# Layer 0 sign tiles shared with GpSimd, interleaved with its adjacency loads, and a rewritten running count of VectorE sign tiles

A Trainium2 kernel in raw Bass, reviewed for correctness before it was run.

## The reference

~~~python
import numpy as np
import jax
import jax.numpy as jnp
def _softmax(x, axis=-1):
    return jax.nn.softmax(x, axis=axis)
def _gelu(x):
    return jax.nn.gelu(x, approximate=True)
def _silu(x):
    return jax.nn.silu(x)
def _sigmoid(x):
    return jax.nn.sigmoid(x)
def _layernorm(x, axis=-1, eps=1e-5):
    m = jnp.mean(x, axis=axis, keepdims=True)
    v = jnp.var(x, axis=axis, keepdims=True)
    return (x - m) / jnp.sqrt(v + eps)
def _scatter_add(tgt, idx, src, axis=0):
    return tgt.at[idx].add(src)
def _segment_sum(src, seg, n):
    return jax.ops.segment_sum(src, seg, n)
kernel_name = 'mk_adj_preln_d2_adj_64_abb032'
def setup_inputs(seed: int = 0):
    np.random.seed(seed)
    _w = jnp.asarray
    def _rec_inputs():
        import jax
        import jax.numpy as jnp
        _gk = jax.random.key(seed)
        x = -0.006082 + 1.001 * jax.random.normal(jax.random.fold_in(_gk, 1), (8192, 64), jnp.float32)
        _a = jax.random.bernoulli(jax.random.fold_in(_gk, 2), 0.000976562, (8192, 8192))
        _a = jnp.logical_or(_a, jnp.swapaxes(_a, -1, -2))
        _a = jnp.logical_or(_a, jnp.eye(8192, dtype=bool))
        adj = _a.astype(jnp.int32)
        return x, adj
    x, adj = _rec_inputs()
    def _L0_gnn_setup():
        import jax, jax.numpy as jnp
        import numpy as np
        ALPHA = 0.2
        NEG_INF = -9000000000000000.0
        key = jax.random.key(seed)
        k1, k2, k3, k4 = jax.random.split(key, 4)
        N, F_IN, F_OUT = (1024, 64, 64)
        h = jax.random.normal(k1, (N, F_IN), dtype=jnp.float32)
        adj = jax.random.randint(k2, (N, N), 0, 2, dtype=jnp.int32)
        lim_W = 1.414 * np.sqrt(6.0 / (F_IN + F_OUT))
        W = jax.random.uniform(k3, (F_IN, F_OUT), minval=-lim_W, maxval=lim_W, dtype=jnp.float32)
        lim_a = 1.414 * np.sqrt(6.0 / (2 * F_OUT + 1))
        a = jax.random.uniform(k4, (2 * F_OUT, 1), minval=-lim_a, maxval=lim_a, dtype=jnp.float32)
        return {'h': h, 'adj': adj, 'W': W, 'a': a}
    _L0_gnn_all = _L0_gnn_setup()
    _L0_gnn_in = {k: v for k, v in _L0_gnn_all.items() if k in ('W', 'a', )}
    del _L0_gnn_all
    def _L1_gnn_setup():
        import jax, jax.numpy as jnp
        import numpy as np
        N = 8192
        F_IN = 64
        F_OUT = 64
        ALPHA = 0.2
        NEG_INF = -9000000000000000.0
        key = jax.random.key(seed)
        k1, k2, k3, k4 = jax.random.split(key, 4)
        h = jax.random.normal(k1, (N, F_IN), dtype=jnp.float32)
        adj = jax.random.randint(k2, (N, N), 0, 2, dtype=jnp.int32)
        W = jax.random.normal(k3, (F_OUT, F_IN), dtype=jnp.float32) * (1.0 / np.sqrt(F_IN))
        a = jax.random.normal(k4, (2 * F_OUT,), dtype=jnp.float32) * (1.0 / np.sqrt(2 * F_OUT))
        return {'h': h, 'adj': adj, 'W': W, 'a': a}
    _L1_gnn_all = _L1_gnn_setup()
    _L1_gnn_in = {k: v for k, v in _L1_gnn_all.items() if k in ('W', 'a', )}
    del _L1_gnn_all
    return {
        "x": x,
        "adj": adj,
        "L0_gnn_W": _L0_gnn_in["W"],
        "L0_gnn_a": _L0_gnn_in["a"],
        "L1_gnn_W": _L1_gnn_in["W"],
        "L1_gnn_a": _L1_gnn_in["a"],
    }
def reference(x, adj, L0_gnn_W, L0_gnn_a, L1_gnn_W, L1_gnn_a):
    import jax
    import jax.numpy as jnp
    def _L0_gnn_ref(h, adj, W, a):
        import jax, jax.numpy as jnp
        import numpy as np
        ALPHA = 0.2
        NEG_INF = -9000000000000000.0
        F_OUT = W.shape[1]
        Wh = h @ W
        a1, a2 = (a[:F_OUT, 0], a[F_OUT:, 0])
        e = (Wh @ a1)[:, None] + (Wh @ a2)[None, :]
        e = jax.nn.leaky_relu(e, negative_slope=ALPHA)
        scores = jnp.where(adj > 0, e, jnp.float32(NEG_INF))
        attention = jax.nn.softmax(scores, axis=1)
        h_prime = attention @ Wh
        return jax.nn.elu(h_prime)
    def _L1_gnn_ref(h, adj, W, a):
        import jax, jax.numpy as jnp
        import numpy as np
        N = 8192
        F_IN = 64
        F_OUT = 64
        ALPHA = 0.2
        NEG_INF = -9000000000000000.0
        Wh = h @ W.T
        a1, a2 = (a[:F_OUT], a[F_OUT:])
        src = Wh @ a1
        dst = Wh @ a2
        e = jax.nn.leaky_relu(src[:, None] + dst[None, :], negative_slope=ALPHA)
        scores = jnp.where(adj > 0, e, NEG_INF)
        attention = jax.nn.softmax(scores, axis=1)
        h_prime = attention @ Wh
        return jax.nn.elu(h_prime)
    h = jnp.maximum(_layernorm(x, axis=-1), 0.0)
    x = x + _L0_gnn_ref(h, adj, L0_gnn_W, L0_gnn_a)
    h = jnp.maximum(_layernorm(x, axis=-1), 0.0)
    x = x + _L1_gnn_ref(h, adj, L1_gnn_W, L1_gnn_a)
    return x
_drawn_inputs = setup_inputs
def setup_inputs(seed=0):
    import zlib
    import numpy as np
    out = dict(_drawn_inputs(seed))
    spreads = {}
    factors = {}
    for name, (base, spread) in spreads.items():
        noise = np.random.default_rng([zlib.crc32(name.encode()), seed]).standard_normal(out[name].shape)
        drawn = base * np.exp(spread * noise) if base else spread * noise
        out[name] = jnp.asarray(drawn.astype(out[name].dtype))
    for name, factor in factors.items():
        out[name] = (out[name] * factor).astype(out[name].dtype)
    return out
~~~

## The kernel before

This version passed the check below.

Parts that the change does not touch are left out, as marked.

~~~python
from contextlib import ExitStack
import numpy as np
import concourse.bass as bass
from concourse import mybir
ALU = mybir.AluOpType
ACT = mybir.ActivationFunctionType
AX = mybir.AxisListType
F32 = mybir.dt.float32
BF16 = mybir.dt.bfloat16
FP16 = mybir.dt.float16
FP8 = mybir.dt.float8e4
I32 = mybir.dt.int32
U16 = mybir.dt.uint16
U8 = mybir.dt.uint8
P = 128
LEAK = 0.2
EPS = 1e-5
BITS = 16
MARK = 0x40
MARKS = 0x4040
STEEP = 1e20
SPREAD = 12.0
TALL = 16.0
SEED = 2.0 ** -80
FAR = 1e30
ABOVE = 1.0001
def gat2_kernel(nc, x, adj, w0, a0, w1, a1, out):
    N, F = x.shape
    TILES = N // P
    GT = 4
    GROUP = GT * P
    GROUPS = N // GROUP
    GTS = (4, 8)
    LGROUPS = tuple(TILES // gt for gt in GTS)
    CTS = (8, 4)
    CHUNKS = tuple(TILES // ct for ct in CTS)
    UTS = (32, 16)
    UNPACKED = 2
    CPU = 4
    BLOCK = CTS[0] * GTS[0] * P
    LAYER = (0, LGROUPS[0] * CHUNKS[0])
    WPT = P // BITS
    LW = 1024
    LT = LW // P
    STEPS = N // LW
    GSTEPS = GT * STEPS
    PACE = GSTEPS // CHUNKS[0]
    AHEAD = 6 * PACE
    NAT = 8
    STAGES = 8
    OWN_BANKS = 2
    H = F + 1
    PARTS = 2
    PIECE = PARTS * H
    COLS = (0, PIECE, 2 * PIECE, 3 * PIECE)
    TOP = 2.0 ** 14
    QT = TILES // 4
    QB = QT // GT
    SB = 8
    SPLITS = TILES // SB
    TOG = 4
    EARLY = 3
    SPANS = (((0, 4),), ((0, EARLY), (EARLY, 4)))
    TURN = (0, 4)
    PROJ = (2, 6)
    ALL = 2 * GSTEPS
    FINISH = 6
    assert GSTEPS == 2 * GROUPS and NAT == 8 and AHEAD == 24 and STAGES == 8
    assert all(c % TOG == 0 and u == CPU * ct and BLOCK == ct * gt * P
               for c, u, ct, gt in zip(CHUNKS, UTS, CTS, GTS))
    def steps_at(c, limit):
        return [s for s in range(AHEAD + c * PACE, AHEAD + (c + 1) * PACE) if s < limit]
    def words_at(c, limit):
        done = [s + 1 for s in range(AHEAD + (c - 2) * PACE, AHEAD + (c - 1) * PACE) if (s + 1) % STEPS == 0]
        return [d // STEPS - 1 for d in done if d <= limit]
    def own_tiles(L, g, c):
        if L == 1:
            return int(c % 4 != 3 and not (isinstance(g, int) and g == 0 and c < 4))
        return int(c % 2 == 1 or (isinstance(g, int) and g >= GROUPS - 2))
    def own_up_to(L, g, c):
        here = sum(own_tiles(L, g, k) for k in range(c + 1))
        usual = sum(own_tiles(0, 0, k) for k in range(CHUNKS[0]))
        before_last = (GROUPS - 2) * usual
        if L == 1:
            start = before_last + 2 * CHUNKS[0]
            if isinstance(g, int) and g == 0:
                return start + here
            first, each = [sum(own_tiles(1, h, k) for k in range(CHUNKS[1])) for h in range(2)]
            return (g - 1) * each + (start + first + here)
        if isinstance(g, int) and g >= GROUPS - 2:
            return before_last + (g - (GROUPS - 2)) * CHUNKS[0] + here
        return g * usual + here
    def chunk(L, g, c):
        return g * CHUNKS[L] + (LAYER[L] + c)
    def where(L, r, e, side):
        if L == 0:
            return r, e
        q = 2 * r + e
        early = q < 3 * OWN_BANKS
        return q // 3 + (6 if early and side else 0), q % 3
    def last_in_bank(L, r, side):
        bank = where(L, r, 1, side)[0]
        return max(k for k in range(GTS[L]) if bank in (where(L, k, 0, side)[0], where(L, k, 1, side)[0]))
    with ExitStack() as ctx:
        def sb(name, shape, dt):
            return ctx.enter_context(nc.sbuf_tensor(name, shape, dt))
        def sem(name):
            return ctx.enter_context(nc.semaphore(name))
        x1 = nc.dram_tensor("x1_scratch", (N, F), F32)
        s_dram = nc.dram_tensor("s_scratch", (2, N), F32)
        d_dram = nc.dram_tensor("d_scratch", (2, N), F32)
        y_general = nc.dram_tensor("y_general", (2, N, F), F32)
        psum = ctx.enter_context(nc.psum_tensor("psum", [P, 8, 512], F32))
        words = sb("words", [P, TILES, N // BITS], U16)
        parts = (sb("parts_d", [P, TILES, PARTS, H], FP16),
                 sb("parts_g", [P, TILES, PARTS, H], FP16))
        work = sb("work", [P, UNPACKED * CPU * BLOCK], U8)
        toggle = sb("toggle", [P, TOG * BLOCK], U8)
        stream = sb("stream", [P, STAGES + NAT, LW], BF16)
        stage = stream[:, 0:STAGES, :]
        natural = stream[:, STAGES:STAGES + NAT, :]
        s_row0 = sb("s_row", [P, 2, GROUP], F32)
        sums0 = sb("sums", [P, GT, 2 * PARTS, H], F32)
        total0 = sb("total", [P, GT, H], F32)
        x_tile0 = sb("x_tile", [P, GT, F], F32)
        y_tile0 = sb("y_tile", [P, GT, F], F32)
        hneg0 = sb("hneg", [P, GT, F], F32)
        th0 = sb("th", [P, GT, F], F32)
        ex0 = sb("ex", [P, GT, F], F32)
        tmp0 = sb("tmp", [P, GT, F], F32)
        rden0 = sb("rden", [P, GT, 1], F32)
        rden1 = sb("rden1", [P, GTS[1], 1], F32)
        ident = sb("ident", [P, P], F32)
# ... lines 134 to 159 left out
        shift = sb("shift", [P, 4], F32)
        minus_d = sb("minus_d", [P, TILES], F32)
        bits = [work.rearrange("p (s j i) -> p s j i", s=UNPACKED, j=ut) for ut in UTS]
        tog = [toggle.rearrange("p (s j i) -> p s j i", s=TOG, j=ct) for ct in CTS]
        stage_f = stream.rearrange("p s w -> p (s w)").bitcast(F32)
        big = GTS[1]
# ... lines 166 to 202 left out
        LC = 8
        vlow = toggle[:, :].bitcast(F32).rearrange("p (c j) -> p c j", j=LW)
        vhigh = work_f[:, TILES * F:2 * TILES * F].rearrange("p (c j) -> p c j", j=LW)
        scores = [vlow[:, c, :] if c < LC // 2 else vhigh[:, c - LC // 2, :] for c in range(LC)]
        nat = natural.rearrange("p s w -> p (s w)").bitcast(U8)
        adj_chunk = nat[:, 0:4 * LW].bitcast(I32)
# ... lines 209 to 235 left out
        wh_mm = sem("wh_mm")
        s_turn = sem("s_turn")
        s_copied = sem("s_copied")
        s_stored = sem("s_stored")
        factors = sem("factors")
        wh_free = sem("wh_free")
        wsq_ready = sem("wsq_ready")
        wnorm_mm = sem("wnorm_mm")
        wnorm_ready = sem("wnorm_ready")
        tall_ready = sem("tall_ready")
        dmax_part = sem("dmax_part")
        dmax_ready = sem("dmax_ready")
        exp_in = sem("exp_in")
        exp_ready = sem("exp_ready")
        whmean_mm = sem("whmean_mm")
        seed_step = sem("seed_step")
        seed_ready = sem("seed_ready")
        scaled = [sem("scaled_dve"), sem("scaled_pool")]
        hi_ready = [sem("hi_dve"), sem("hi_pool")]
        parts_ready = [sem("parts_dve"), sem("parts_pool")]
        stage_in = [sem(f"stage_in{s}") for s in range(STAGES)]
        conv = sem("conv")
        packed = sem("packed")
        stored = sem("stored")
        row_in = sem("row_in")
        sign_ready = sem("sign_ready")
        signs_dve = sem("signs_dve")
        chunk_used = sem("chunk_used")
        unpacked = sem("unpacked")
        anded = sem("anded")
        masks_ready = sem("masks_ready")
        bank_done = sem("bank_done")
        bank_free = sem("bank_free")
        sums_free = sem("sums_free")
        neg_ready = sem("neg_ready")
        tanh_ready = sem("tanh_ready")
        finish_step = sem("finish_step")
        y_ready = sem("y_ready")
        xt_in = sem("xt_in")
        y_stored = sem("y_stored")
        tail_act = sem("tail_act")
        tail_dve = sem("tail_dve")
        tail_step = sem("tail_step")
        tail_neg = sem("tail_neg")
        tail_tanh = sem("tail_tanh")
        tail_y = sem("tail_y")
        def pair(name):
            return [sem(f"{name}_{l}") for l in range(2)]
        unsafe_ready = sem("unsafe_ready")
        gen_d_turn = pair("gen_d_turn")
        gen_d_copied = pair("gen_d_copied")
        gen_d_stored = pair("gen_d_stored")
        gen_x_in = pair("gen_x_in")
        gen_in = pair("gen_in")
        gen_masked = pair("gen_masked")
# ... lines 291 to 301 left out
        LAST = LGROUPS[1] - 1
        TAIL = GTS[1] // 2
        TAIL_ACT = [q for q in range(2 * GTS[1]) if q // 3 % 2 == 0]
        TAIL_DVE = [q for q in range(2 * GTS[1]) if q // 3 % 2 == 1]
        def tail_sums(q):
            return sums_of[1][:, q // 2, PARTS * (q % 2):PARTS * (q % 2 + 1), :].rearrange("p k h -> p (k h)")
        def tail_factor(q):
            return uv[:, q % 2, LAST * GTS[1] + q // 2:LAST * GTS[1] + q // 2 + 1]
        def tail_row_done(eng, r):
            last = last_in_bank(1, r, 1)
            if last < GTS[1] - 1:
                eng.wait_ge(bank_done, LAST * (GTS[1] - 1) + (LGROUPS[0] * (GTS[0] - 1) + last + 1))
            else:
                eng.wait_ge(chunk_used, chunk(1, LAST, CHUNKS[1] - 1) + (TOG + 1))
        def when_unsafe(eng, L, body):
            eng.wait_ge(unsafe_ready, L + 1)
            flag_value = eng.value_load(unsafe[0:1, L:L + 1], min_val=0, max_val=2)
            with eng.If(flag_value > 0):
                body()
        def settled(eng):
            eng.sem_inc(apart, 1)
        adj_t = adj.rearrange("(r p) (l w) -> r p l w", p=P, w=LW)
# ... lines 324 to 327 left out
        def _(sp):
# ... lines 329 to 341 left out
            def move(L, g):
# ... lines 343 to 348 left out
                settled(sp)
                sp.dma_start(x_tiles[L][:, :, :], src[:, bass.ds(g * gt, gt), :]).then_inc(xt_in, 16)
                sp.wait_ge(y_ready, gg + 1)
                settled(sp)
                sp.dma_start(dst[:, bass.ds(g * gt, gt), :], y_tiles[L][:, :, :]).then_inc(y_stored, 16)
                sp.wait_ge(y_stored, (gg + 1) * 16)
                settled(sp)
            def load_row(L, g):
                gg = g + L * LGROUPS[0]
                rows = GTS[L] * P
                if not (isinstance(g, int) and g + L == 0):
                    sp.wait_ge(row_in, gg * 16)
                into = s_rows[L]
                sp.dma_start(into[:, g % 2, :] if isinstance(g, int) else into[:, bass.ds(g % 2, 1), :].rearrange("p o i -> p (o i)"),
                             s_dram[L:L + 1, bass.ds(g * rows, rows)].to_broadcast((P, rows))).then_inc(row_in, 16)
            def general(L):
                sp.wait_ge(gen_d_copied[L], 1)
# ... lines 366 to 394 left out
            with sp.Fori(2, GROUPS) as g:
                sp.wait_ge(masks_ready, (g - 1) * CHUNKS[0])
                settled(sp)
                load_row(0, g)
# ... lines 399 to 410 left out
            with sp.Fori(2, LGROUPS[1]) as g:
                sp.wait_ge(masks_ready, (g - 1) * CHUNKS[1] + LAYER[1])
                settled(sp)
                load_row(1, g)
                move(1, g - 2)
            move(1, LGROUPS[1] - 2)
            sp.wait_ge(finish_step, (LGROUPS[0] + LAST) * FINISH)
            sp.dma_start(x_tiles[1][:, :, :], src_of[1].rearrange("(t p) f -> p t f", p=P)[:, LAST * GTS[1]:TILES, :]
                         ).then_inc(xt_in, 16)
            for h in range(2):
                t0 = LAST * GTS[1] + h * TAIL
                sp.wait_ge(tail_y, h + 1)
                sp.dma_start(dst_of[1].rearrange("(t p) f -> p t f", p=P)[:, t0:t0 + TAIL, :],
                             y_tiles[1][:, h * TAIL:(h + 1) * TAIL, :]).then_inc(y_stored, 16)
            sp.wait_ge(y_stored, (LGROUPS[0] + LAST + 2) * 16)
            when_unsafe(sp, 1, lambda: replace(1, 0, 4, 1))
        @block.scalar
        def _(act):
            act.sem_inc(stored, 2)
            act.sem_inc(bank_free, GT)
            def store_words(g, k):
                r = g * GT + k
                act.wait_ge(packed, (r + 1) * STEPS + NAT)
                settled(act)
                nc.scalar.copy(words[:, :, bass.ds(r * WPT, WPT)],
                               psum[:, 4 + k % 2, 0:TILES * WPT].rearrange("p (t w) -> p t w", t=TILES)
                               ).then_inc(stored, 1)
            def square_of(L, q):
                act.wait_ge(centred, 4 * L + q + 1)
                if L == 1 and q >= 2:
                    act.wait_ge(var_sums, 4 * L + q - 1)
                nc.scalar.activation(square[L][q], xall[L][:, q * QT:(q + 1) * QT, :], ACT.Square
# ... lines 443 to 448 left out
            def rectify(L, b0, b1):
                for b in range(b0, b1):
                    act.wait_ge(turned, L * GROUPS + b + 1)
                    nc.scalar.activation(ht[:, b % 2, :], psum[:, TURN[L] + b % 2, 0:2 * P], ACT.Relu
                                         ).then_inc(ht_ready, 1)
                    if L == 0 and b % 8 == 7:
                        store_words(0, b // 8)
            def prepare(L):
# ... lines 457 to 464 left out
                def round_off(i):
                    for k in range(2):
                        for e in range(2):
                            act.wait_ge(scaled[e], i * 2 + (L * SPLITS + k + 1))
                            settled(act)
                            nc.scalar.copy(parts[e][:, bass.ds((i * 2 + k) * SB, SB), 0, 0:F],
                                           rest[:, e, k, :, :]).then_inc(hi_ready[e], 1)
                if L == 0:
                    store_words(0, 2)
                    for i in range(SPLITS // 2):
                        round_off(i)
                        if i > 0:
                            store_words(0, i + 2)
                else:
                    with act.Fori(0, SPLITS // 2) as i:
                        round_off(i)
            def general(L):
                act.wait_ge(gen_d_turn[L], 1)
                nc.scalar.copy(d_turned, psum[0:TILES, TURN[L] + 1, 0:P]).then_inc(gen_d_copied[L], 1)
                with act.Fori(0, TILES) as r:
                    for c in range(LC):
                        act.wait_ge(gen_scores[L], r * LC + (c + 1))
                        settled(act)
                        nc.scalar.activation(scores[c], scores[c], ACT.Exp, bias=minus_max).then_inc(gen_probs[L], 1)
                    for c in range(LC):
                        act.wait_ge(gen_turned[L], r * LC + (c + 1))
                        act.wait_ge(gen_mm[L], r * LC + (c + 1))
                        settled(act)
                        nc.scalar.copy(probs_t, psum[:, 0:2, :].rearrange("p b (t i) -> p (b t) i", i=P)
                                       ).then_inc(gen_lhs[L], 1)
                    act.wait_ge(gen_neg[L], r + 1)
                    settled(act)
                    nc.scalar.activation(th0[:, 0, :], hneg0[:, 0, :], ACT.Tanh, scale=0.5).then_inc(gen_tanh[L], 1)
                act.wait_ge(gen_y[L], TILES)
            def signs(L, g, c):
                n = chunk(L, g, c)
                act.wait_ge(chunk_used, n + 1)
                row = (s_rows[L][:, g % 2, :] if isinstance(g, int)
                       else s_rows[L][:, bass.ds(g % 2, 1), :].rearrange("p o i -> p (o i)"))
                settled(act)
                for j in range(CTS[L] - own_tiles(L, g, c)):
                    t = c * CTS[L] + j
                    ins = nc.scalar.activation(tog[L][:, c % TOG, j, :], row, ACT.Relu,
                                               scale=STEEP, bias=steep_d[:, t:t + 1])
                ins.then_inc(sign_ready, 1)
            def take_sums(L, g, side):
                gt = GTS[L]
                act.wait_ge(sums_free, g + (L * LGROUPS[0] + 1))
                for r in range(gt):
                    last = last_in_bank(L, r, side)
                    if last < gt - 1:
                        act.wait_ge(bank_done, g * (gt - 1) + (L * LGROUPS[0] * (GTS[0] - 1) + last + 1))
                    else:
                        act.wait_ge(chunk_used, chunk(L, g, CHUNKS[L] - 1) + (TOG + 1))
                    settled(act)
                    for e in range(2):
                        bank, third = where(L, r, e, side)
                        ins = nc.scalar.activation(sums_of[L][:, r, PARTS * e:PARTS * (e + 1), :].rearrange("p k h -> p (k h)"),
                                                   psum[:, bank, COLS[third]:COLS[third + 1]], ACT.Copy,
                                                   scale=uv[:, e, bass.ds(g * GTS[L] + r, 1)])
                    ins.then_inc(bank_free, 1)
            def tanh(L, g):
                act.wait_ge(neg_ready, g + (L * LGROUPS[0] + 1))
                settled(act)
                nc.scalar.activation(th_of[L][:, :, :], hneg_of[L][:, :, :], ACT.Tanh, scale=0.5)
                nc.scalar.activation(ex_of[L][:, :, :], hneg_of[L][:, :, :], ACT.Exp).then_inc(tanh_ready, 1)
            def group(L, g, limit, first, side=0):
                act.wait_ge(row_in, (g + (L * LGROUPS[0] + 1)) * 16)
                for c in range(CHUNKS[L]):
                    signs(L, g, c)
                    if L == 0:
                        for k in words_at(c, limit):
                            store_words(g + 1, k)
                    if not first:
                        if L == 0 and c == 1:
                            take_sums(0, g - 1, 0)
                        if L == 0 and c == 5:
                            tanh(0, g - 1)
                        if L == 1 and c == 2:
                            take_sums(1, g - 1, 1 - side)
                        if L == 1 and c == 13:
                            tanh(1, g - 1)
            act.wait_ge(const_dve, 2)
# ... lines 548 to 554 left out
            group(0, 0, ALL, True)
            with act.Fori(1, GROUPS - 2) as g:
                group(0, g, ALL, False)
            group(0, GROUPS - 2, GSTEPS, False)
# ... lines 559 to 571 left out
            group(1, 0, 0, True)
            with act.Fori(0, LGROUPS[1] // 2 - 1) as h:
                group(1, h * 2 + 1, 0, False, 1)
                group(1, h * 2 + 2, 0, False, 0)
            group(1, LGROUPS[1] - 1, 0, False, 1)
            act.wait_ge(sums_free, LAST + (LGROUPS[0] + 1))
            for q in TAIL_ACT:
                tail_row_done(act, q // 2)
                bank, third = where(1, q // 2, q % 2, 1)
                nc.scalar.activation(tail_sums(q), psum[:, bank, COLS[third]:COLS[third + 1]], ACT.Copy,
                                     scale=tail_factor(q)).then_inc(tail_act, 1)
            for h in range(2):
                rows = slice(h * TAIL, (h + 1) * TAIL)
                act.wait_ge(tail_neg, h + 1)
                nc.scalar.activation(th_of[1][:, rows, :], hneg_of[1][:, rows, :], ACT.Tanh, scale=0.5)
                nc.scalar.activation(ex_of[1][:, rows, :], hneg_of[1][:, rows, :], ACT.Exp).then_inc(tail_tanh, 1)
        @block.gpsimd
        def _(pool):
            nc.gpsimd.memset(ident[:, :], 0.0).then_inc(const_pool, 1)
            pool.wait_ge(const_pool, 1)
            nc.gpsimd.affine_select(out=ident[:, :], in_=ident[:, :], compare_op=ALU.not_equal, fill=1.0, base=0,
                                    pattern=[[-1, P]], channel_multiplier=1).then_inc(const_pool, 1)
            def load_adj(row_tile, first_step, steps=range(STEPS)):
                for s in steps:
                    slot = s % STAGES
                    pool.wait_ge(conv, first_step + (s + 1))
                    pool.dma_start(stage[:, slot, :], adj_t[bass.ds(row_tile, 1), :, s, :].rearrange("r p w -> (r p) w")
                                 ).then_inc(stage_in[slot], 16)
            def reduce_tops(L):
                pool.wait_ge(dmax_part, L + 1)
                nc.gpsimd.partition_all_reduce(top[:, :], tops[:, :], P,
                                               bass.bass_isa.ReduceOp.max).then_inc(dmax_ready, 1)
            pool.wait_ge(x_in[2], 16)
            for r in range(GT - 1):
                load_adj(r, r * STEPS)
            load_adj(GT - 1, (GT - 1) * STEPS, range(0, STEPS // 2))
            reduce_tops(0)
            load_adj(GT - 1, (GT - 1) * STEPS, range(STEPS // 2, STEPS))
            with pool.Fori(GT, TILES) as r:
                load_adj(r, r * STEPS)
            reduce_tops(1)
        @block.vector
        def _(dve):
            dve.sem_inc(conv, STAGES)
            dve.sem_inc(wh_free, 2)
            dve.sem_inc(parts_ready[0], 2)
            dve.sem_inc(parts_ready[1], 2)
            dve.sem_inc(sums_free, 1)
            links = [0]
            def link(ins):
                links[0] += 1
                ins.then_inc(chain, 1)
                dve.wait_ge(chain, links[0])
            def constants():
                nc.vector.memset(ones[:, :], 1.0)
                nc.vector.memset(waug[:, :, :, :], 0.0)
                nc.vector.memset(ones_w[:, :], 1.0)
                nc.vector.memset(seed[:, F:H], SEED)
                nc.vector.memset(seed_w[:, :], 0.0).then_inc(const_dve, 1)
                by_bit = power.rearrange("p (b w e) -> p b w e", b=8, w=WPT)
                for b in range(8):
                    for e in range(2):
                        ins = nc.vector.memset(by_bit[:, b, :, e], float(2 ** (b + 8 * e)))
                link(ins)
                dve.wait_ge(const_pool, 2)
                link(nc.vector.tensor_tensor(hot, ident[:, :], power, ALU.mult))
                link(nc.vector.tensor_reduce(packing_sum, hot.rearrange("p (b w e) -> p w b e", b=8, w=WPT), AX.XY,
                                             ALU.add))
# ... lines 640 to 649 left out
            def convert(eights, s):
                dve.wait_ge(stage_in[s % STAGES], (eights + (s // STAGES + 1)) * 16)
                dve.wait_ge(packed, eights * 8 + (s + 1))
                nc.vector.tensor_scalar(natural[:, s % NAT, :], stage[:, s % STAGES, :], 0.0, None,
                                        ALU.is_gt).then_inc(conv, 1)
            def centre(L, q):
                t = slice(q * QT, (q + 1) * QT)
# ... lines 657 to 693 left out
            def prepare(L):
                dve.wait_ge(wh_free, 2 + (L + 1) * GROUPS)
                link(nc.vector.tensor_scalar(minus_d[:, :], sd[:, :, 1], -1.0, None, ALU.mult))
                nc.vector.tensor_reduce(tops[:, 0:1], sd[:, :, 1], AX.X, ALU.max)
                nc.vector.tensor_reduce(tops[:, 1:2], minus_d[:, :], AX.X, ALU.max).then_inc(dmax_part, 1)
                if L == 0:
                    for s in range(20, 28):
# ... lines 701 to 778 left out
            GEN_STEPS = 5 * LC + 6 + 3 * LC + LC + 2 + 7
            HALF = LC // 2
            def general(L):
                dve.sem_inc(gen_masked[L], 1)
                with dve.Fori(0, TILES) as r:
# ... lines 784 to 790 left out
                    for half, region in enumerate((vlow, vhigh)):
# ... lines 792 to 802 left out
                        done[0] += 5 * (HALF - 1)
                    link(nc.vector.tensor_copy(s_cur, sd[:, bass.ds(r, 1), 0]))
                    link(nc.vector.tensor_reduce(row_max, chunk_max, AX.X, ALU.max))
                    link(nc.vector.tensor_tensor(row_max, row_max, s_cur, ALU.add))
# ... lines 807 to 809 left out
                    for half, region in enumerate((vlow, vhigh)):
                        settled(dve)
                        with dve.Fori(0, HALF) as c:
                            score = quarter_of(region, c)
                            link(nc.vector.tensor_scalar(score, score, s_cur, None, ALU.add), c * 3)
# ... lines 815 to 818 left out
                    for half, region in enumerate((vlow, vhigh)):
                        settled(dve)
                        with dve.Fori(0, HALF) as c:
                            dve.wait_ge(gen_probs[L], r * LC + (c + half * HALF + 1))
                            link(nc.vector.tensor_reduce(chunk_sum[:, bass.ds(c + half * HALF, 1)], quarter_of(region, c),
                                                         AX.X, ALU.add), c)
                        done[0] += HALF - 1
# ... lines 826 to 840 left out
            def unpack(L, g, u):
                n = chunk(L, g, (u - 1) * CPU)
                if not (isinstance(g, int) and n <= 0):
                    dve.wait_ge(chunk_used, n + TOG)
                gt, ut = GTS[L], UTS[L]
                half = CPU * BLOCK
                w = words[:, u * ut:(u + 1) * ut, bass.ds(g * (gt * WPT), gt * WPT)].rearrange(
                    "p t (k m) -> p t k m", k=gt)
                b_out = work[:, (u % UNPACKED) * half:(u % UNPACKED + 1) * half].bitcast(U16).rearrange(
                    "p (t k b m) -> p t k b m", t=ut, k=gt, b=8)
                for b in range(8):
                    up = 6 - b
                    ins = nc.vector.tensor_scalar(
                        b_out[:, :, :, b, :], w, abs(up), MARKS,
                        ALU.logical_shift_left if up >= 0 else ALU.logical_shift_right, ALU.bitwise_and)
                ins.then_inc(unpacked, 1)
            def own_signs(L, g, c):
                dve.wait_ge(chunk_used, chunk(L, g, c) + 1)
                dve.wait_ge(row_in, (g + (L * LGROUPS[0] + 1)) * 16)
                row = (s_rows[L][:, g % 2, :] if isinstance(g, int)
                       else s_rows[L][:, bass.ds(g % 2, 1), :].rearrange("p o i -> p (o i)"))
                for j in range(CTS[L] - own_tiles(L, g, c), CTS[L]):
                    t = c * CTS[L] + j
                    ins = nc.vector.tensor_scalar(tog[L][:, c % TOG, j, :], row, minus_d[:, t:t + 1], float(MARK),
                                                  ALU.is_gt, ALU.mult)
                ins.then_inc(signs_dve, 1)
            def masks(L, g, c, between):
                n = chunk(L, g, c)
                edge = bits[L][:, (c // CPU) % UNPACKED, (c % CPU) * CTS[L]:(c % CPU + 1) * CTS[L], :].rearrange(
                    "p j i -> p (j i)").bitcast(I32)
                pos = tog[L][:, c % TOG, :, :].rearrange("p j i -> p (j i)").bitcast(I32)
                if own_tiles(L, g, c):
                    if c == 0:
                        own_signs(L, g, 0)
                    dve.wait_ge(signs_dve, own_up_to(L, g, c))
                between(0)
                dve.wait_ge(sign_ready, n + 1)
                if c % CPU == 0:
                    dve.wait_ge(unpacked, g * (CHUNKS[L] // CPU) + ((LAYER[L] + c) // CPU + 1))
                nc.vector.tensor_tensor(pos, edge, pos, ALU.bitwise_and).then_inc(anded, 1)
                between(1)
                if c + 1 < CHUNKS[L] and own_tiles(L, g, c + 1):
                    own_signs(L, g, c + 1)
                dve.wait_ge(anded, n + 1)
                nc.vector.tensor_tensor(edge, edge, pos, ALU.bitwise_xor).then_inc(masks_ready, 1)
                between(2)
            def finish(L, g, step):
                gg = g + L * LGROUPS[0]
                gt = GTS[L]
                before = gg * FINISH
                parts4, sum1, inv, h, hn = sums_of[L], total_of[L], rden_of[L], tmp_of[L], hneg_of[L]
                if step == 0:
                    dve.wait_ge(bank_free, g * gt + (L * TILES + gt + GT))
                    nc.vector.tensor_tensor(parts4[:, :, 0:2, :], parts4[:, :, 0:2, :], parts4[:, :, 2:4, :],
                                            ALU.add).then_inc(finish_step, 1)
                if step == 1:
                    dve.wait_ge(finish_step, before + 1)
                    nc.vector.tensor_tensor(sum1[:, :, :], parts4[:, :, 0, :], parts4[:, :, 1, :],
                                            ALU.add).then_inc(finish_step, 1)
                if step == 2:
                    dve.wait_ge(finish_step, before + 2)
                    dve.sem_inc(sums_free, 1)
                    nc.vector.reciprocal(inv[:, :, :], sum1[:, :, F:H]).then_inc(finish_step, 1)
                if step == 3:
                    dve.wait_ge(finish_step, before + 3)
                    nc.vector.tensor_tensor(h[:, :, :], sum1[:, :, 0:F], inv[:, :, :].to_broadcast((P, gt, F)),
                                            ALU.mult).then_inc(finish_step, 1)
                if step == 4:
                    dve.wait_ge(finish_step, before + 4)
                    nc.vector.tensor_scalar(hn[:, :, :], h[:, :, :], 0.0, None, ALU.min).then_inc(neg_ready, 1)
                if step == 5:
# ... lines 912 to 918 left out
                if step == 7:
                    dve.wait_ge(finish_step, before + FINISH)
                    if not (isinstance(g, int) and gg == 0):
                        dve.wait_ge(y_stored, gg * 16)
                    nc.vector.tensor_tensor(y_tiles[L][:, :, :], hn[:, :, :], h[:, :, :], ALU.add).then_inc(y_ready, 1)
# ... lines 924 to 931 left out
            def tail(h, step):
# ... lines 933 to 940 left out
                if step == 0:
                    dve.wait_ge(tail_act, sum(q // GTS[1] <= h for q in TAIL_ACT))
                    dve.wait_ge(tail_dve, sum(q // GTS[1] <= h for q in TAIL_DVE))
                    counts(nc.vector.tensor_tensor(parts4[:, :, 0:2, :], parts4[:, :, 0:2, :], parts4[:, :, 2:4, :], ALU.add))
                if step == 1:
# ... lines 946 to 956 left out
                if step == 5:
                    dve.wait_ge(xt_in, (LGROUPS[0] + LGROUPS[1]) * 16)
                    counts(nc.vector.scalar_tensor_tensor(ht1, ht1, 0.0, x_tiles[1][:, rows, :], ALU.max, ALU.add))
                if step == 6:
# ... lines 961 to 963 left out
                if step == 7:
                    wait_step(6)
                    dve.wait_ge(y_stored, (LGROUPS[0] + LAST) * 16)
                    nc.vector.tensor_tensor(y_tiles[1][:, rows, :], hn, ht1, ALU.add).then_inc(tail_y, 1)
            def finish_between(L, g, c, k):
# ... lines 969 to 977 left out
                elif k == 1:
# ... lines 979 to 984 left out
                    if c == 15:
                        finish(1, g, 7)
            def group(L, g, limit, first):
                if L == 0:
                    dve.wait_ge(stored, g * GT + (GT + 2))
                for c in range(CHUNKS[L]):
                    if c % CPU == 0:
# ... lines 992 to 1044 left out
            with dve.Fori(1, LGROUPS[1]) as g:
                group(1, g, 0, False)
            dve.wait_ge(sums_free, LAST + (LGROUPS[0] + 1))
            tail_rows(0)
            for step in range(2):
# ... lines 1050 to 1060 left out
        def _(pe):
# ... lines 1062 to 1077 left out
            def pack(g, s):
# ... lines 1079 to 1081 left out
                if s % STEPS == 0:
                    pe.wait_ge(stored, g * GT + k + 1)
                settled(pe)
                for j in range(LT):
# ... lines 1086 to 1154 left out
            def seed_bank(L, g, r, side):
                for e in range(2):
                    bank, third = where(L, r, e, side)
                    if third == 0:
# ... lines 1159 to 1162 left out
                        else:
                            back = 2 if bank < OWN_BANKS or bank >= 6 else 1
                            pe.wait_ge(bank_free, g * GTS[1] + (TILES + GT - back * GTS[1] + last + 1))
                            width = COLS[min(3, 2 * GTS[1] - 3 * (bank if bank < 6 else bank - 6))]
                        nc.tensor.matmul(psum[:, bank, 0:width], ones_w[:, :], seed_w[:, 0:width],
                                         start=True, stop=False, skip_group_check=True)
            def group(L, g, limit, side=0):
                for c in range(CHUNKS[L]):
# ... lines 1171 to 1176 left out
                    for r in range(GTS[L]):
# ... lines 1178 to 1188 left out
                        if c == CHUNKS[L] - 1 and r < GTS[L] - 1:
                            ins.then_inc(bank_done, 1)
                    ins.then_inc(chunk_used, 1)
                    if L == 0:
                        for s in steps_at(c, limit)[2:]:
# ... lines 1194 to 1211 left out
_INS = ["x", "adj", "L0_gnn_W", "L0_gnn_a", "L1_gnn_W", "L1_gnn_a"]
def kernel(**inputs):
# ... lines 1214 to 1218 left out
    for name in _INS:
        a = np.ascontiguousarray(inputs[name])
        arrays[f"in_{name}_dram"] = a
        args.append(nc.dram_tensor(f"in_{name}_dram", a.shape, _mybir.dt.from_np(a.dtype), kind="ExternalInput").ap())
    args.append(nc.dram_tensor("out_dram", inputs["x"].shape, _mybir.dt.float32, kind="ExternalOutput").ap())
# ... lines 1224 to 1227 left out
~~~

## The change

In layer 0 each chunk needs eight sign tiles. This version hands the last tile of every even chunk to GpSimd, so ScalarE always computes seven and VectorE takes one tile in odd chunks only. GpSimd's adjacency loads are regrouped from row 7 on, so that each sign falls half-way through a row's loads, and the last two groups' signs follow the final load. With layer 0 now regular over its groups, `own_up_to` becomes a single closed formula for both layers.

~~~diff
--- before.py
+++ after.py
@@ -64,8 +64,9 @@
     TURN = (0, 4)
     PROJ = (2, 6)
     ALL = 2 * GSTEPS
     FINISH = 6
+    SIGN_FROM = 7
     assert GSTEPS == 2 * GROUPS and NAT == 8 and AHEAD == 24 and STAGES == 8
     assert all(c % TOG == 0 and u == CPU * ct and BLOCK == ct * gt * P
                for c, u, ct, gt in zip(CHUNKS, UTS, CTS, GTS))
     def steps_at(c, limit):
@@ -75,22 +76,15 @@
         return [d // STEPS - 1 for d in done if d <= limit]
     def own_tiles(L, g, c):
         if L == 1:
             return int(c % 4 != 3 and not (isinstance(g, int) and g == 0 and c < 4))
-        return int(c % 2 == 1 or (isinstance(g, int) and g >= GROUPS - 2))
+        return c % 2
+    def pool_tiles(L, c):
+        return int(L == 0 and c % 2 == 0)
     def own_up_to(L, g, c):
         here = sum(own_tiles(L, g, k) for k in range(c + 1))
-        usual = sum(own_tiles(0, 0, k) for k in range(CHUNKS[0]))
-        before_last = (GROUPS - 2) * usual
-        if L == 1:
-            start = before_last + 2 * CHUNKS[0]
-            if isinstance(g, int) and g == 0:
-                return start + here
-            first, each = [sum(own_tiles(1, h, k) for k in range(CHUNKS[1])) for h in range(2)]
-            return (g - 1) * each + (start + first + here)
-        if isinstance(g, int) and g >= GROUPS - 2:
-            return before_last + (g - (GROUPS - 2)) * CHUNKS[0] + here
-        return g * usual + here
+        before = L * LGROUPS[0] * sum(own_tiles(0, 0, k) for k in range(CHUNKS[0]))
+        return g * sum(own_tiles(L, 0, k) for k in range(CHUNKS[L])) + (before + here)
     def chunk(L, g, c):
         return g * CHUNKS[L] + (LAYER[L] + c)
     def where(L, r, e, side):
         if L == 0:
@@ -259,8 +253,9 @@
         stored = sem("stored")
         row_in = sem("row_in")
         sign_ready = sem("sign_ready")
         signs_dve = sem("signs_dve")
+        signs_pool = sem("signs_pool")
         chunk_used = sem("chunk_used")
         unpacked = sem("unpacked")
         anded = sem("anded")
         masks_ready = sem("masks_ready")
@@ -501,9 +496,9 @@
                 act.wait_ge(chunk_used, n + 1)
                 row = (s_rows[L][:, g % 2, :] if isinstance(g, int)
                        else s_rows[L][:, bass.ds(g % 2, 1), :].rearrange("p o i -> p (o i)"))
                 settled(act)
-                for j in range(CTS[L] - own_tiles(L, g, c)):
+                for j in range(CTS[L] - own_tiles(L, g, c) - pool_tiles(L, c)):
                     t = c * CTS[L] + j
                     ins = nc.scalar.activation(tog[L][:, c % TOG, j, :], row, ACT.Relu,
                                                scale=STEEP, bias=steep_d[:, t:t + 1])
                 ins.then_inc(sign_ready, 1)
@@ -596,8 +591,17 @@
                     slot = s % STAGES
                     pool.wait_ge(conv, first_step + (s + 1))
                     pool.dma_start(stage[:, slot, :], adj_t[bass.ds(row_tile, 1), :, s, :].rearrange("r p w -> (r p) w")
                                  ).then_inc(stage_in[slot], 16)
+            def pool_sign(g, c):
+                pool.wait_ge(chunk_used, chunk(0, g, c) + 1)
+                pool.wait_ge(row_in, (g + 1) * 16)
+                row = (s_row0[:, g % 2, :] if isinstance(g, int)
+                       else s_row0[:, bass.ds(g % 2, 1), :].rearrange("p o i -> p (o i)"))
+                t = (c + 1) * CTS[0] - 1
+                settled(pool)
+                nc.gpsimd.tensor_scalar(tog[0][:, c % TOG, CTS[0] - 1, :], row, minus_d[:, t:t + 1], float(MARK),
+                                        ALU.is_gt, ALU.mult).then_inc(signs_pool, 1)
             def reduce_tops(L):
                 pool.wait_ge(dmax_part, L + 1)
                 nc.gpsimd.partition_all_reduce(top[:, :], tops[:, :], P,
                                                bass.bass_isa.ReduceOp.max).then_inc(dmax_ready, 1)
@@ -606,10 +610,19 @@
                 load_adj(r, r * STEPS)
             load_adj(GT - 1, (GT - 1) * STEPS, range(0, STEPS // 2))
             reduce_tops(0)
             load_adj(GT - 1, (GT - 1) * STEPS, range(STEPS // 2, STEPS))
-            with pool.Fori(GT, TILES) as r:
+            for r in range(GT, SIGN_FROM):
                 load_adj(r, r * STEPS)
+            with pool.Fori(0, GROUPS - 2) as g:
+                for j in range(GT):
+                    load_adj(g * GT + (SIGN_FROM + j), g * (GT * STEPS) + (SIGN_FROM + j) * STEPS, range(0, STEPS // 2))
+                    pool_sign(g, 2 * j)
+                    load_adj(g * GT + (SIGN_FROM + j), g * (GT * STEPS) + (SIGN_FROM + j) * STEPS, range(STEPS // 2, STEPS))
+            load_adj(TILES - 1, (TILES - 1) * STEPS)
+            for g in range(GROUPS - 2, GROUPS):
+                for j in range(GT):
+                    pool_sign(g, 2 * j)
             reduce_tops(1)
         @block.vector
         def _(dve):
             dve.sem_inc(conv, STAGES)
@@ -873,8 +886,10 @@
                     if c == 0:
                         own_signs(L, g, 0)
                     dve.wait_ge(signs_dve, own_up_to(L, g, c))
                 between(0)
+                if pool_tiles(L, c):
+                    dve.wait_ge(signs_pool, g * (CHUNKS[0] // 2) + (c // 2 + 1))
                 dve.wait_ge(sign_ready, n + 1)
                 if c % CPU == 0:
                     dve.wait_ge(unpacked, g * (CHUNKS[L] // CPU) + ((LAYER[L] + c) // CPU + 1))
                 nc.vector.tensor_tensor(pos, edge, pos, ALU.bitwise_and).then_inc(anded, 1)
~~~

## The check

The check is the build for the chip, then a run in the instruction-level simulator with its race detector on. The run must end, and the outputs must be finite and agree with the reference within bounds. The ways it can end:

A. it passes
B. a data race: two accesses to the same memory (SBUF, PSUM or DRAM) that nothing orders, a PSUM bank conflict among them
C. a semaphore race: a wait that different increments can meet, or an increment or clear that is not ordered with a wait and can change what the wait sees
D. deadlock or hang: instructions wait on each other for ever, whether the build finds the cycle, the simulator stops, or the run times out
E. NaN or inf turns up in an output or on the way
F. wrong values: finite, but they differ from the reference by more than the check allows
G. a read of memory that was never written or still holds another tile's data, or an access out of bounds
H. the build refuses the kernel: no space, an operand or instruction that the hardware rules do not allow, or a check of the builder such as low-precision accumulation
I. the chip stops the program with an error

## The review, before the run

**GpSimd sign tiles, layer 0.** ScalarE writes tiles 0 to 6 and GpSimd writes tile 7 in even chunks. In odd chunks VectorE writes tile 7. No tile is missed or written twice.
- Reuse of a `tog` slot is guarded by `pool.wait_ge(chunk_used, chunk(0, g, c) + 1)`, the same bound ScalarE uses.
- `signs_pool` gets 4 increments per group, 64 in all. The wait `g * (CHUNKS[0] // 2) + (c // 2 + 1)` ends at 64.
- `minus_d` is written before the `dmax_part` increment, and `reduce_tops(0)` waits for that before any `pool_sign`. Layer 1 rewrites `minus_d` only after VectorE has waited for all 64 signs.
- `s_row0` is reloaded only after `masks_ready` covers the whole group that used the slot, and those masks now wait for GpSimd.
- One thing cannot be closed from the visible lines. If layer 0 preparation keeps data in `toggle`, the first GpSimd writes are ordered only by GpSimd's own waits, `row_in`, `conv` and `dmax_part` among them.

**Loads and deadlock.** Rows 0–6, then 14·4 = 56 rows, then row 63 make 64.
- `pool_sign(0, 0)` sits behind 60 loads. The last of these needs `conv` at 60, which is 52 conversions after the initial 8.
- `store_words` and `steps_at` put about 56 conversions before group 0, rising by 4 per chunk. Each later even chunk in the loop keeps a margin of 4.
- `pool_sign(14, 0)` needs all 512 loads, so 504 conversions. Groups up to 13 supply exactly 504. This is tight but not circular.

**Operands.** The GpSimd instruction has SBUF operands only. It uses the same operators as VectorE's `own_signs`, and its [P,1] scalar is fp32.

**`signs_dve` counts.** Layer 0 gives 4 per group, so `g * 4 + here` is right, and layer 1 starts at 16·4 = 64.

For layer 1 the new formula multiplies `g` by `sum(own_tiles(L, 0, k) ...)`. `own_tiles(1, 0, k)` has an exception for the integer group 0: `not (isinstance(g, int) and g == 0 and c < 4)`. The sum is therefore 9, while every group from 1 on makes 12 increments. The old code kept `first` and `each` apart for this reason.

| group | increments before it | wait base |
|---|---|---|
| 0 | 64 | 64 |
| 1 | 73 | 73 |
| 2 | 85 | 82 |
| 3 | 97 | 91 |
| 7 | 145 | 127 |

From group 2 on, the wait is 3(g−1) too low.

Take g = 2, c = 0. `own_signs` will raise the count from 85 to 86, but `dve.wait_ge(signs_dve, ...)` asks for 83, which has already been reached. The next access is `nc.vector.tensor_tensor(pos, edge, pos, ALU.bitwise_and)`. It reads and overwrites the tile that the unfinished `tensor_scalar` is writing.

Nothing else closes the gap:
- `sign_ready` comes from ScalarE, which does not wait for that tile.
- `unpacked` covers c = 4, 8 and 12 if the unpack is issued after their `own_signs`. At c = 0 the sign is issued inside `masks`, apparently after the unpack.
- For c = 1, `own_signs` is issued after the AND of the previous chunk, so `anded` does not cover it. The XOR that follows signals `masks_ready`, which VectorE does not wait for here.

Both instructions run on VectorE, but issue order alone does not make a read after write safe there. The Trainium skill's "VectorE: DVE Perf Modes" page says the pipeline drain is no visibility fence and that a semaphore is needed. This kernel follows that rule with `link`, `anded` and `finish_step`.

The wait is too low, so it causes no hang. All increments come from one engine in order, so it is not a semaphore race. The detector should report unordered accesses to `toggle`.

**Least trusted place:** `own_up_to` for layer 1, groups 2 to 7.

Chances: A 6%, B 84%, C 2%, D 4%, E 0.5%, F 2%, G 0.5%, H 1%, I 0%.

Forecast: B.

## The result

The version failed with a data race.

~~~text
RaceCondition: Single-core race (core 0)
READ(toggle) without proper synchronization with prior op WRITE(toggle) which is DVE instruction #1665, but this READ is only synchronized with DVE instructions through #1664.
Prior Instruction I-5080 : DVE TensorScalarPtr out=[dt.uint8@toggle_set+3072:[[16384, 128], [1, 1024]]] in=[dt.float32@stream_set:R[DVE_tmp_5087][[8192, 128], [1, 1024]], dt.float32@minus_d_set+3:[[64, 128], [1, 1]], 64] op0=AluOpType.is_gt reverse0=False op1=AluOpType.mult reverse1=False apply_transpose=False is_tensor_scalar_addr=False is_scalar_tensor_tensor=False is_tensor_tensor_scan=False negate_second_output=False  update:S[signs_dve]++1
Current Instruction I-5100 : DVE TensorTensor wait:S[unpacked]>=R[DVE_tmp_5097] out=[dt.int32@toggle_set:[[4096, 128], [1, 1024]]] in=[dt.int32@work_set:[[8192, 128], [1, 1024]], dt.int32@toggle_set:[[4096, 128], [1, 1024]]] op=AluOpType.bitwise_and  update:S[anded]++1
~~~

## The repair

A later version passed the same check. Against the failing version:

~~~diff
--- before.py
+++ after.py
@@ -76,20 +76,26 @@
         return [d // STEPS - 1 for d in done if d <= limit]
     def own_tiles(L, g, c):
         if L == 1:
             return int(c % 4 != 3 and not (isinstance(g, int) and g == 0 and c < 4))
         return c % 2
     def pool_tiles(L, c):
         return int(L == 0 and c % 2 == 0)
     def own_up_to(L, g, c):
         here = sum(own_tiles(L, g, k) for k in range(c + 1))
-        before = L * LGROUPS[0] * sum(own_tiles(0, 0, k) for k in range(CHUNKS[0]))
-        return g * sum(own_tiles(L, 0, k) for k in range(CHUNKS[L])) + (before + here)
+        usual = sum(own_tiles(0, 0, k) for k in range(CHUNKS[0]))
+        if L == 0:
+            return g * usual + here
+        start = LGROUPS[0] * usual
+        if isinstance(g, int) and g == 0:
+            return start + here
+        first, each = [sum(own_tiles(1, h, k) for k in range(CHUNKS[1])) for h in range(2)]
+        return (g - 1) * each + (start + first + here)
     def chunk(L, g, c):
         return g * CHUNKS[L] + (LAYER[L] + c)
     def where(L, r, e, side):
         if L == 0:
             return r, e
         q = 2 * r + e
         early = q < 3 * OWN_BANKS
         return q // 3 + (6 if early and side else 0), q % 3
     def last_in_bank(L, r, side):
@@ -586,48 +592,48 @@
             pool.wait_ge(const_pool, 1)
             nc.gpsimd.affine_select(out=ident[:, :], in_=ident[:, :], compare_op=ALU.not_equal, fill=1.0, base=0,
                                     pattern=[[-1, P]], channel_multiplier=1).then_inc(const_pool, 1)
             def load_adj(row_tile, first_step, steps=range(STEPS)):
                 for s in steps:
                     slot = s % STAGES
                     pool.wait_ge(conv, first_step + (s + 1))
                     pool.dma_start(stage[:, slot, :], adj_t[bass.ds(row_tile, 1), :, s, :].rearrange("r p w -> (r p) w")
                                  ).then_inc(stage_in[slot], 16)
-            def pool_sign(g, c):
+            def pool_sign(g, side, c):
                 pool.wait_ge(chunk_used, chunk(0, g, c) + 1)
                 pool.wait_ge(row_in, (g + 1) * 16)
-                row = (s_row0[:, g % 2, :] if isinstance(g, int)
-                       else s_row0[:, bass.ds(g % 2, 1), :].rearrange("p o i -> p (o i)"))
                 t = (c + 1) * CTS[0] - 1
                 settled(pool)
-                nc.gpsimd.tensor_scalar(tog[0][:, c % TOG, CTS[0] - 1, :], row, minus_d[:, t:t + 1], float(MARK),
+                nc.gpsimd.tensor_scalar(tog[0][:, c % TOG, CTS[0] - 1, :], s_row0[:, side, :], minus_d[:, t:t + 1], float(MARK),
                                         ALU.is_gt, ALU.mult).then_inc(signs_pool, 1)
             def reduce_tops(L):
                 pool.wait_ge(dmax_part, L + 1)
                 nc.gpsimd.partition_all_reduce(top[:, :], tops[:, :], P,
                                                bass.bass_isa.ReduceOp.max).then_inc(dmax_ready, 1)
             pool.wait_ge(x_in[2], 16)
             for r in range(GT - 1):
                 load_adj(r, r * STEPS)
             load_adj(GT - 1, (GT - 1) * STEPS, range(0, STEPS // 2))
             reduce_tops(0)
             load_adj(GT - 1, (GT - 1) * STEPS, range(STEPS // 2, STEPS))
             for r in range(GT, SIGN_FROM):
                 load_adj(r, r * STEPS)
-            with pool.Fori(0, GROUPS - 2) as g:
-                for j in range(GT):
-                    load_adj(g * GT + (SIGN_FROM + j), g * (GT * STEPS) + (SIGN_FROM + j) * STEPS, range(0, STEPS // 2))
-                    pool_sign(g, 2 * j)
-                    load_adj(g * GT + (SIGN_FROM + j), g * (GT * STEPS) + (SIGN_FROM + j) * STEPS, range(STEPS // 2, STEPS))
+            with pool.Fori(0, GROUPS // 2 - 1) as h:
+                for p in range(2 * GT):
+                    row_tile = h * (2 * GT) + (SIGN_FROM + p)
+                    first_step = h * (2 * GT * STEPS) + (SIGN_FROM + p) * STEPS
+                    load_adj(row_tile, first_step, range(0, STEPS // 2))
+                    pool_sign(h * 2 + p // GT, p // GT, 2 * (p % GT))
+                    load_adj(row_tile, first_step, range(STEPS // 2, STEPS))
             load_adj(TILES - 1, (TILES - 1) * STEPS)
             for g in range(GROUPS - 2, GROUPS):
                 for j in range(GT):
-                    pool_sign(g, 2 * j)
+                    pool_sign(g, g % 2, 2 * j)
             reduce_tops(1)
         @block.vector
         def _(dve):
             dve.sem_inc(conv, STAGES)
             dve.sem_inc(wh_free, 2)
             dve.sem_inc(parts_ready[0], 2)
             dve.sem_inc(parts_ready[1], 2)
             dve.sem_inc(sums_free, 1)
             links = [0]
~~~

## Which parts matter

Each of these was run through the same check:

- only the part of the repair at lines 85 to 86 (from `before = L * LGROUPS[0] * sum(own_tiles(0, 0, k) for k in range(CHUNKS`) of the failing version: passed the check

## Why

**The fault.** The changed `own_up_to` computes how many `signs_dve` increments must have arrived before chunk c of group g may use VectorE's sign tile. Its closing line is:

`return g * sum(own_tiles(L, 0, k) for k in range(CHUNKS[L])) + (before + here)`

This takes group 0 as the pattern for every group. In layer 1 that is false, because `own_tiles` returns `int(c % 4 != 3 and not (isinstance(g, int) and g == 0 and c < 4))`. Group 0 takes tiles in 9 of its 16 chunks, and each later group takes them in 12. Each such chunk raises `signs_dve` by one.

Layer 0 leaves 16 · 4 = 64 increments, and layer 1's group 0 brings the count to 73. Group 1 starts at 73 and the formula gives 64 + 9 = 73, which is right. Group 2 starts at 85, but the formula gives 82. From group 1 on the wait is 3(g−1) too low.

**How the message arises.** At g = 2, c = 0, these steps follow in code order:
1. `own_signs(L, g, 0)` issues the `tensor_scalar` whose completion makes the count 86.
2. `dve.wait_ge(signs_dve, own_up_to(L, g, c))` asks for 82 + 1 = 83. The count is already 85, so the wait passes at once.
3. The waits on `sign_ready` and `unpacked` do not cover that `tensor_scalar`. The first comes from ScalarE, and the message shows the second reaching no further than #1664.
4. `nc.vector.tensor_tensor(pos, edge, pos, ALU.bitwise_and)` reads the tile.

The message fits this place:
- The write is 1024 elements wide, which is layer 1's tile (layer 0's is 512).
- It lies at `toggle_set+3072`, tile 3 of slot 0, with scalar `minus_d_set+3`, so t = 3 and c = 0.
- The row's address is in a register, so g is a loop variable and at least 1.
- The write is #1665, and the read is ordered only through #1664.

The same shortage holds at c = 1, where the wait is 84 and 87 is needed. No report was shown for it.

**The repair.** The new `own_up_to` gives layer 1 its own base again: `first` for group 0, `each` for the later groups, and `(g - 1) * each + (start + first + here)`. At g = 2, c = 0 that is 12 + 64 + 9 + 1 = 86, the value that the awaited instruction produces. This is a cure: the wait now names the completion of the write.

The run with only this part, at lines 85 to 86, passed. The other changes are therefore not needed for this check: `pool_sign` taking a `side` argument, and the GpSimd loop covering two groups per trip. That run also clears the rest of the change under this check, including GpSimd's sign tiles, `signs_pool` and the split loads.

**Not settled.** The message does not print the trip. That it is g = 2 rests on the arithmetic, which makes it the first trip with too low a wait. What #1664 is, and what `between(0)` issues at c = 0, stand in lines left out. The reason for the two-group GpSimd loop is not shown.

## On a chip

Harm is possible but not shown. The Trainium skill's page "VectorE: DVE Perf Modes" records stale data when a VectorE instruction reads what the previous one has just written with no semaphore, and says that one intervening VectorE instruction removes it; a stale sign tile would give wrong edge masks. Here the racing tile is the last quarter of the AND's operand and a wait on ScalarE stands before the AND, so nothing shown settles whether the late bytes would actually be seen.

## The review in hindsight

The review named the cause, the place and the letter. The deciding step was to evaluate the new closed formula for layer 1 against the increments actually made: "The sum is therefore 9, while every group from 1 on makes 12 increments." Tabulating group by group showed that group 1 still agrees and group 2 is the first to fall short.

It then took g = 2, c = 0 with 83 against 86 and ruled out the other waits that might have ordered the two instructions. That is the chunk the message points to, by `minus_d_set+3` and slot 0 of `toggle`. It also argued correctly that this wait, too low on a semaphore raised by one engine, gives neither a hang nor a semaphore race.

Its open point, that layer 0's preparation might keep data in `toggle` when GpSimd first writes there, is cleared for this check by the passing run of the `own_up_to` repair alone. There is no real flaw to name.

## What to carry to other kernels

When a running semaphore count is folded into one closed formula, evaluate it for at least three groups and compare it with the increments the producer really makes, above all where one trip is an exception. Here group 0 and group 1 agreed, and group 2 was the first to show that the first group had been used as the pattern for all. A wait that is too low does not itself hang: it can pass early and leave the data unordered. This holds between two VectorE instructions too, since the skill's VectorE page says program order there does not make a read after write safe.
